# A change to a kernel

A Trainium2 kernel in raw Bass. Each change is traced through the code before it is run; then its result is given, and at the end why.

## The inputs

From the reference program:

~~~python
kernel_name = 'mk_seq_postln_d1_jaxref_r4_38a46f'
~~~

The reference program's inputs, by name, type and shape:

~~~text
L0_attn_hidden_states: float32 [2, 2048, 256]
L0_attn_Wq: float32 [256, 1024]
L0_attn_Wk: float32 [256, 128]
L0_attn_Wv: float32 [256, 128]
L0_attn_Wo: float32 [512, 256]
L0_ffn_fast_b: float32 [16, 16]
L0_ffn_w_fc: float32 [1024, 256]
L0_ffn_w_proj: float32 [256, 1024]
L0_ffn_u: float32 [1024, 16]
L0_ffn_v: float32 [16, 256]
L0_ffn_gate: float32 []
~~~

## The kernel

This version passes the check below. Parts that the changes do not touch are left out, as marked.

~~~python
from contextlib import ExitStack
import numpy as np
import concourse.bass as bass
from concourse import mybir
F32 = mybir.dt.float32
F32R = mybir.dt.float32r
ALU = mybir.AluOpType
ACT = mybir.ActivationFunctionType
AX_X = mybir.AxisListType.X
P = 128
BATCH, SEQ, HID = 2, 2048, 256
HEADS, KVH, D = 8, 2, 64
ROT = D // 4
FFN, RANK = 1024, 16
EPS = 1e-5
CHUNK = 512
NCH = SEQ // CHUNK
PAIRS = HEADS // 2
UNITS = NCH * PAIRS
STEPS = SEQ // P
HC = HID // P
KEYCH = SEQ // CHUNK
TILES = CHUNK // P
MAXES = 2 * TILES * KEYCH
# ... lines 25 to 30 stand in the diff
AHEAD = 3
PRIME = 4
def done(n):
    return n + PRIME
def attention_steps(eng, emit):
    for k in range(HEAD):
        emit(0, k)
    with eng.Fori(0, NCH - 1) as c:
        for k in range(HEAD, HEAD + PAIRS * STEPS):
            emit(c, k)
    for k in range(HEAD, PAIRS * STEPS):
        emit(NCH - 1, k)
def first(c, p):
# ... lines 44 to 50 stand in the diff
            return ctx.enter_context(nc.sbuf_tensor(name, shape, dt))
        def ps(name, shape):
            return ctx.enter_context(nc.psum_tensor(name, shape, F32))
        def sem(name):
            return ctx.enter_context(nc.semaphore(name))
        wqg_sb = sb("wqg_sb", [P, HC, 2 * HEADS * D])
        wk_sb = sb("wk_sb", [P, HC, P])
        wv_sb = sb("wv_sb", [P, HC, P])
        wo_sb = sb("wo_sb", [P, PAIRS, HID])
        wfcT = sb("wfcT", [P, HC, FFN])
        wpT = sb("wpT", [P, JT, HID], F32R)
        wp_scale = sb("wp_scale", [P, HID])
        ident = sb("ident", [P, P])
# ... lines 64 to 81 stand in the diff
        max8 = sb("max8", [P, 2 * TILES])
        mrow = sb("mrow", [2 * TILES, P], F32R)
        oge = sb("oge", [P, 3, CHUNK])
        o_sb, g_sb, e_sb = oge[:, 0, :], oge[:, 1, :], oge[:, 2, :]
        stats = sb("stats", [P, TILES, 6])
        mv = sb("mv", [P, TILES, 2])
        var_eps = sb("var_eps", [P, TILES])
# ... lines 89 to 125 stand in the diff
        q_ready = sem("q_ready")
        v_ready = sem("v_ready")
        max_ready = sem("max_ready")
# ... lines 129 to 136 left out
        ffn1_ready = sem("ffn1_ready")
        ffn2_ready = sem("ffn2_ready")
        PE_SEMS = [q_ready, v_ready, max_ready, mt_ready, scores_ready, pv_done, den_ready, gate_ready,
# ... lines 140 to 146 stand in the diff
        attn_copied = sem("attn_copied")
        x1t_copied = sem("x1t_copied")
# ... lines 149 to 151 left out
        ACT_SEMS = [q_copied, v_copied, *rounded, probs_ready, gate_copied, o_copied, attn_copied,
# ... lines 153 to 167 left out
        DVE_SEMS = [maxed, max8_done, m_copied, sum_b, den_used, recip_done, ln_chain, res_done, sq_split, y2_summed,
                    y2_done, var_ready, x1_done, post_done]
# ... lines 170 to 204 stand in the diff
            cols = slice(hd * CHUNK, (hd + 1) * CHUNK)
            total, part = acc[:, p % 2, cols], probs[:, k % RING, cols]
            if t == 1:
                eng.wait_ge(probs_ready, done(n + 1))
                eng.wait_ge(den_ready, done(b * UNITS + c * PAIRS + p - 1))
                ops.tensor_tensor(total, probs[:, (k - 1) % RING, cols], part, ALU.add).then_inc(summed, 2)
            elif t > 1:
                eng.wait_ge(probs_ready, done(n + 1))
                eng.wait_ge(summed, done(n))
                ops.tensor_tensor(total, total, part, ALU.add).then_inc(summed, 1)
        block = ctx.enter_context(nc.Block())
        @block.sync
# ... lines 217 to 257 stand in the diff
            def place_max(b, c, p):
                sp.wait_ge(m_copied, done(b * UNITS + c * PAIRS + p + 1))
                sp.dma_start(raw_words(qb[D:D + 1, p % PAIRS, :, :]), raw_words(mrow[:, :])).then_inc(m_placed, 16)
            def step(b):
# ... lines 262 to 290 stand in the diff
                    n = b * NCH + c
                    if c == 0:
                        sp.wait_ge(og_step, done(2 * UNITS * (b + 1)))
                    sp.wait_ge(res_done, done(n * TILES))
                    sp.dma_start(xres, x_tiles[:, n, :, :]).then_inc(xres_loaded, 16)
                load_residual(0)
                with sp.If(b < BATCH - 1):
                    sp.wait_ge(gate_ready, done((b + 1) * UNITS))
                    sp.dma_start(xT_sb[:, :, :], xT_v[:, :, SEQ:2 * SEQ]).then_inc(xT_loaded, 16)
                load_residual(1)
                for c in range(NCH):
                    n = b * NCH + c
                    sp.wait_ge(post_done, done(n + 1))
                    sp.dma_start(out_tiles[:, n, :, :], yout).then_inc(y_stored, 16)
                    if c + 2 < NCH:
                        load_residual(c + 2)
            sp.wait_ge(y_stored, 16 * (BATCH * NCH + 1))
        @block.tensor
# ... lines 309 to 315 stand in the diff
                mm = nc.tensor.matmul(sc[:, j // 2, (j % 2) * HID:(j % 2 + 1) * HID],
                                      uT_sb[:, j * P:(j + 1) * P], bv_sb, start=True, stop=True)
            mm.then_inc(setup_pe, 1)
            pe.wait_ge(setup_dve, 1)
            banks = [mx[:, 0, :], mx[:, 1, :], ob[:, :], misc[:, :]]
            for h in range(HC):
                for j in range(JT):
                    tr = nc.tensor.transpose(banks[2 * h + j // 4][:, (j % 4) * P:(j % 4 + 1) * P],
                                             wfc_w[:, j, h * P:(h + 1) * P], ident[:, :])
            tr.then_inc(setup_pe, 1)
            pe.wait_ge(setup_dve, 2)
            for j in range(JT):
                for h in range(HC):
                    tr = nc.tensor.transpose(sc[:, j // 2, (j % 2) * HID + h * P:(j % 2) * HID + (h + 1) * P],
                                             wp_w[:, h, j * P:(j + 1) * P], ident[:, :])
# ... lines 331 to 337 stand in the diff
            def project(w, col, chunk, semaphore):
                for h in range(HC):
                    mm = nc.tensor.matmul(misc[:, :], w[:, h, col:col + P],
                                          xT_sb[:, h, bass.ds(chunk * CHUNK, CHUNK)],
                                          start=(h == 0), stop=(h == HC - 1))
                mm.then_inc(semaphore, 1)
            def v_group(g, b):
                for i in range(TILES):
                    tile = g * TILES + i
                    for h in range(HC):
                        mm = nc.tensor.matmul(sc[:, g, i * P:(i + 1) * P], xT_sb[:, h, tile * P:(tile + 1) * P],
                                              wv_sb[:, h, :], start=(h == 0), stop=(h == HC - 1))
                mm.then_inc(v_ready, 1)
            def row_max(b, c, p, j):
# ... lines 352 to 359 stand in the diff
                                 start=True, stop=True).then_inc(max_ready, 1)
            def max_transpose(b, c, p):
                pe.wait_ge(max8_done, done(b * UNITS + c * PAIRS + p + 1))
                nc.tensor.transpose(misc[0:2 * TILES, 0:P], max8[:, :], ident[:, :]).then_inc(mt_ready, 1)
            def scores(b, c, k):
                p, t = k // STEPS, k % STEPS
                n = (b * UNITS + c * PAIRS) * STEPS + k
                keys, kv = slice(t * P, (t + 1) * P), p % PAIRS // 2
                if t == 0:
                    pe.wait_ge(m_placed, 16 * (b * UNITS + c * PAIRS + p + 2))
                pe.wait_ge(probs_ready, done(n - 1))
                for hd in range(2):
                    nc.tensor.matmul(sc[:, 2 * (k % 2) + hd, :], ka[:, kv, keys], qa[:, p % PAIRS, hd, :],
                                     start=True, stop=False)
                for hd in range(2):
                    mm = nc.tensor.matmul(sc[:, 2 * (k % 2) + hd, :], kb[0:D + 1, kv, keys],
                                          qb[0:D + 1, p % PAIRS, hd, :], start=False, stop=True)
                mm.then_inc(scores_ready, 1)
            def weighted_v(b, c, k):
# ... lines 379 to 382 left out
                if t == 0:
                    pe.wait_ge(o_copied, done(b * UNITS + c * PAIRS + p))
                for hd in range(2):
                    mm = nc.tensor.matmul(ob[hd * D:(hd + 1) * D, :], v_sb[:, t, kv * D:(kv + 1) * D],
                                          probs[:, k % RING, hd * CHUNK:(hd + 1) * CHUNK],
                                          start=(t == 0), stop=(t == STEPS - 1))
                mm.then_inc(pv_done, 1)
            def denominators(b, c, p):
# ... lines 391 to 393 left out
                for hd in range(2):
                    mm = nc.tensor.matmul(misc[hd * D:(hd + 1) * D, :], ones[:, :],
                                          acc[:, p % 2, hd * CHUNK:(hd + 1) * CHUNK], start=True, stop=True)
                mm.then_inc(den_ready, 1)
            def step(b):
                def emit(c, k):
# ... lines 400 to 422 left out
                    if t == 9:
                        if has_q(c, p):
                            pe.wait_ge(q_copied, done(b * STAGES + c * PAIRS + PRO + p + 1))
# ... lines 426 to 434 left out
            def output_projection(n, c):
                pe.wait_ge(attn_copied, done(n * HC))
                for h in range(HC):
                    for p in range(PAIRS):
                        mm = nc.tensor.matmul(sc[:, h, :], wo_sb[:, p, h * P:(h + 1) * P],
                                              og[:, c * PAIRS + p, :], start=(p == 0), stop=(p == PAIRS - 1))
                    mm.then_inc(attn_ready, 1)
            def output_transposes(n):
                pe.wait_ge(attn_copied, done((n + 1) * HC))
                pe.wait_ge(res_done, done(n * TILES))
# ... lines 445 to 450 left out
            def x1_transposes(n, x1):
                pe.wait_ge(x1_done, done((n + 1) * TILES))
# ... lines 453 to 457 left out
            def ffn_up(n):
                pe.wait_ge(x1t_copied, done((n + 1) * HC))
                for j in range(JT):
                    if j >= 2:
                        pe.wait_ge(relu_done, done(n * JT + j - 1))
                    for h in range(HC):
                        mm = nc.tensor.matmul(mx[:, j % 2, :], wfcT[:, h, j * P:(j + 1) * P], x1T[:, h, :],
                                              start=(h == 0), stop=(h == HC - 1))
                    mm.then_inc(ffn1_ready, 1)
            def ffn_down(n):
                pe.wait_ge(sq_split, done((n + 1) * JT))
                pe.wait_ge(y2_done, done(n * TILES))
                for i in range(TILES):
                    bank = (ob if i < 2 else misc)[:, (i % 2) * HID:(i % 2 + 1) * HID]
                    for j in range(JT):
                        for part in (sq_high, sq_low):
                            mm = nc.tensor.matmul(bank, part[:, j, i * P:(i + 1) * P], wpT[:, j, :],
                                                  start=(j == 0 and part is sq_high),
                                                  stop=(j == JT - 1 and part is sq_low))
                    if i % 2:
                        mm.then_inc(ffn2_ready, 1)
# ... lines 479 to 499 stand in the diff
                max_transpose(b, 0, 0)
                for j in range(4, LEAD):
                    row_max(b, 0, 1, j)
                pe.wait_ge(v_copied, done((b + 1) * TILES))
                scores(b, 0, 0)
                attention_steps(pe, step(b))
                pe.wait_ge(gate_copied, done((b + 1) * UNITS))
# ... lines 507 to 511 left out
                for c in range(NCH):
# ... lines 513 to 516 left out
                    if c + 2 < NCH:
                        if c + 2 == NCH - 1:
                            pe.wait_ge(og_step, done(2 * UNITS * (b + 1)))
# ... lines 520 to 522 left out
        def _(act):
            for s in ACT_SEMS:
                act.sem_inc(s, PRIME)
            act.wait_ge(setup_pe, 1)
            nc.scalar.copy(bv_sb, misc[0:RANK, 0:HID]).then_inc(setup_act, 1)
            act.wait_ge(setup_pe, 3)
            for h in range(HC):
                for q, bank in enumerate(([mx[:, 0, :], mx[:, 1, :]], [ob[:, :], misc[:, :]])[h]):
                    last = nc.scalar.copy(wfcT[:, h, q * CHUNK:(q + 1) * CHUNK], bank)
            last.then_inc(setup_act, 1)
            act.wait_ge(setup_pe, 4)
            for q in range(4):
# ... lines 535 to 550 stand in the diff
                               sc[:, g, :].rearrange("p (a c) -> p a c", a=TILES)).then_inc(v_copied, 1)
            def copy_o(b, c, p):
                unit = b * UNITS + c * PAIRS + p
                act.wait_ge(pv_done, done((unit + 1) * STEPS))
                act.wait_ge(og_step, done(2 * unit))
                nc.scalar.copy(o_sb, ob[:, :]).then_inc(o_copied, 1)
            def step(b):
                def emit(c, k):
                    p, t = k // STEPS, k % STEPS
                    unit = b * UNITS + c * PAIRS + p
                    n = (b * UNITS + c * PAIRS) * STEPS + k
# ... lines 562 to 565 left out
                    nc.scalar.activation(probs[:, k % RING, :].rearrange("p (h n) -> p h n", h=2),
                                         sc[:, 2 * (k % 2):2 * (k % 2) + 2, :], ACT.Exp,
                                         scale=float(D) ** -0.5).then_inc(probs_ready, 1)
# ... lines 569 to 582 stand in the diff
                for h in range(HC):
                    act.wait_ge(attn_ready, done(n * HC + h + 1))
                    nc.scalar.copy(attnT[:, h, :], sc[:, h, :]).then_inc(attn_copied, 1)
# ... lines 586 to 588 left out
            def copy_x1(n):
                act.wait_ge(ffn1_ready, done(n * JT))
                for h in range(HC):
                    act.wait_ge(x1t_ready, done(n * HC + h + 1))
                    nc.scalar.copy(x1T[:, h, :], mx[:, h, :]).then_inc(x1t_copied, 1)
            def relu(n, j):
                act.wait_ge(sq_split, done(n * JT + j + 1 - len(relu_ring)))
                act.wait_ge(ffn1_ready, done(n * JT + j + 1))
                nc.scalar.activation(relu_ring[j % 4], mx[:, j % 2, :], ACT.Relu).then_inc(relu_done, 1)
            def round_square(n, j):
                if j == 0:
                    act.wait_ge(ffn2_ready, done(2 * n))
                act.wait_ge(squared, done(n * JT + j + 1))
# ... lines 602 to 614 stand in the diff
                deviation(2 * b * NCH)
                copy_attention(b * NCH + 1)
# ... lines 617 to 632 left out
        def _(pool):
            for s in POOL_SEMS:
                pool.sem_inc(s, PRIME)
            def gated(b, c, p):
                unit = b * UNITS + c * PAIRS + p
                pool.wait_ge(recip_done, done(PARTS * (unit + 1)))
                nc.gpsimd.tensor_tensor(e_sb, e_sb, g_sb, ALU.mult).then_inc(og_step, 1)
                pool.wait_ge(og_step, done(2 * unit + 1))
                pool.wait_ge(o_copied, done(unit + 1))
                nc.gpsimd.tensor_tensor(og[:, c * PAIRS + p, :], o_sb, e_sb, ALU.mult)\
                  .then_inc(og_step, 1)
            def step(b):
                def emit(c, k):
                    p, t = k // STEPS, k % STEPS
                    add_exponentials(pool, nc.gpsimd, b, c, k, 0, sum_a)
# ... lines 648 to 666 stand in the diff
                    n = b * NCH + c
                    for j in range(JT):
                        pool.wait_ge(relu_done, done(n * JT + j + 1))
                        square = relu_ring[j % 4]
                        nc.gpsimd.tensor_tensor(square, square, square, ALU.mult).then_inc(squared, 1)
        @block.vector
        def _(dve):
# ... lines 674 to 680 stand in the diff
                chain[0] += 1
# ... lines 682 to 688 stand in the diff
            link(nc.vector.tensor_scalar(full[:, JT:JT + HC], full[:, JT:JT + HC], 1.0 / FFN, 1e-5, ALU.mult, ALU.max))
            nc.vector.tensor_scalar(half, full, 0.5, None, ALU.mult)
            link(nc.vector.tensor_scalar(neg, full, -0.5, None, ALU.mult))
            def ternary(dst, w, q):
                times = (full[:, q:q + 1], ALU.mult) if q < JT else (None, ALU.bypass)
                nc.vector.tensor_scalar(dst, w, half[:, q:q + 1], times[0], ALU.is_gt, times[1])
                return nc.vector.tensor_scalar(w, w, neg[:, q:q + 1], times[0], ALU.is_lt, times[1])
            for j in range(JT):
# ... lines 697 to 703 stand in the diff
            dve.wait_ge(setup_pe, 2)
            for j in range(JT):
                last = nc.vector.scalar_tensor_tensor(
                    out=wfc_w[:, j, :], in0=sc[:, j // 2, (j % 2) * HID:(j % 2 + 1) * HID],
                    scalar=gate_sb[:, 0:1], in1=wfc_w[:, j, :], op0=ALU.mult, op1=ALU.add)
            last.then_inc(setup_dve, 1)
            nc.vector.tensor_tensor(wp_w, wp_w, wp_nat, ALU.subtract).then_inc(setup_dve, 1)
            def reduce_max(b, c, p, j):
                unit = b * UNITS + c * PAIRS + p
# ... lines 713 to 715 left out
                column = j % (2 * TILES) * KEYCH + j // (2 * TILES)
# ... lines 717 to 730 left out
            def fold_denominator(b, c, p):
# ... lines 732 to 734 left out
                nc.vector.scalar_tensor_tensor(out=e_sb, in0=e_sb, scalar=1.0, in1=misc[:, :],
                                               op0=ALU.add, op1=ALU.mult).then_inc(den_used, 1)
# ... lines 737 to 763 left out
            LN_LINKS = 2 * TILES + 2
            setup_links = chain[0]
            def variances(count, src):
                base = setup_links + count * LN_LINKS
                end = TILES - 1
                nc.vector.bn_stats(stats[:, 0, :], src[:, 0, :]).then_inc(ln_chain, 1)
                for i in range(end):
                    dve.wait_ge(ln_chain, done(base + 2 * i + 1))
                    nc.vector.bn_stats(stats[:, i + 1, :], src[:, i + 1, :]).then_inc(ln_chain, 1)
                    nc.vector.bn_aggr(mv[:, i, :], stats[:, i, :]).then_inc(ln_chain, 1)
                dve.wait_ge(ln_chain, done(base + 2 * end + 1))
                nc.vector.tensor_scalar_add(var_eps[:, 0:end], mv[:, 0:end, 1], EPS).then_inc(ln_chain, 1)
                nc.vector.bn_aggr(mv[:, end, :], stats[:, end, :]).then_inc(ln_chain, 1)
                dve.wait_ge(ln_chain, done(base + 2 * TILES + 1))
                nc.vector.tensor_scalar_add(var_eps[:, end:TILES], mv[:, end:TILES, 1], EPS).then_inc(var_ready, 1)
            def normalise(count, src, dst, signal):
# ... lines 780 to 782 left out
                for i in range(TILES):
                    last = nc.vector.tensor_scalar(dst[:, i, :], src[:, i, :], mv[:, i, 0:1], rstd[:, i:i + 1],
                                                   ALU.subtract, ALU.mult)
                    if signal is not None:
                        last.then_inc(signal, 1)
                return last
            def first_norm(n, c, count):
                dve.wait_ge(xres_loaded, 16 * (n + 1))
                for i in range(TILES):
                    if i % 2 == 0:
                        dve.wait_ge(tr_ready, done(2 * n + i // 2 + 1))
                    nc.vector.tensor_tensor(y1[:, i, :], sc[:, 2 + i // 2, (i % 2) * HID:(i % 2 + 1) * HID],
                                            xres[:, i, :], ALU.add).then_inc(res_done, 1)
                dve.wait_ge(res_done, done((n + 1) * TILES))
                variances(count, y1)
                normalise(count, y1, x1s[c % 2], x1_done)
            def second_sum(n, c, count):
                for i in range(TILES):
                    if i % 2 == 0:
                        dve.wait_ge(ffn2_ready, done(2 * n + i // 2 + 1))
                    bank = (ob if i < 2 else misc)[:, (i % 2) * HID:(i % 2 + 1) * HID]
                    nc.vector.tensor_tensor(y2[:, i, :], bank, wp_scale[:, :], ALU.mult).then_inc(y2_done, 1)
                for i in range(TILES):
                    dve.wait_ge(y2_done, done(n * TILES + i + 1))
                    last = nc.vector.tensor_tensor(y2[:, i, :], y2[:, i, :], x1s[c % 2][:, i, :], ALU.add)
                last.then_inc(y2_summed, 1)
                dve.wait_ge(y2_summed, done(n + 1))
                variances(count, y2)
            def second_norm(n, count):
                dve.wait_ge(y_stored, 16 * (n + 1))
                normalise(count, y2, yout, None).then_inc(post_done, 1)
            def split_square(n, j):
                dve.wait_ge(sq_rounded, done(n * JT + j + 1))
# ... lines 816 to 825 stand in the diff
                for j in range(LEAD):
# ... lines 827 to 833 stand in the diff
                    reciprocal(b, NCH - 1, PAIRS - 1, q)
                count = 2 * NCH * b
# ... lines 836 to 847 left out
                second_norm((b + 1) * NCH - 1, count + 2 * NCH - 1)
def has_q(c, p):
# ... lines 850 to 877 stand in the diff
    aps = {k: nc.dram_tensor(f"in_{k}", v.shape, mybir.dt.from_np(v.dtype), kind="ExternalInput").ap()
           for k, v in arrays.items()}
    out = nc.dram_tensor("out_y", (BATCH * SEQ, HID), F32, kind="ExternalOutput").ap()
    layer_kernel(nc, out=out, **aps)
    r = _run(nc, [{f"in_{k}": v for k, v in arrays.items()}], core_ids=[0])
    return r.results[0]["out_y"].reshape(BATCH, SEQ, HID)
~~~

## The check

Each version is built for the chip and then run in the instruction-level simulator with its race detector on. The run must end, and the outputs must be finite and agree with the reference within bounds. A version can fail by a data race, a semaphore race, a deadlock, NaN or inf, wrong values, a read of memory that it has not written, or a refusal by the build. The simulator fills memory that was never written with NaN and refuses most reads of bytes that still belong to an earlier tile.

## Change 1, to the kernel above

~~~diff
--- before.py
+++ after.py
@@ -25,6 +25,7 @@
 JT = FFN // P
 STAGES = NCH + UNITS
 RING = 4
+SLOTS = 4
 LEAD = 12
 HEAD = 8
 PARTS = 4
@@ -44,7 +45,7 @@
     return isinstance(c, int) and c == 0 and p == 0
 def exists(c, p, ahead):
     return not (isinstance(c, int) and c == NCH - 1 and p + ahead >= PAIRS)
-def layer_kernel(nc, x, xT, wq, wk, wv, wo, fast_bT, w_fc, w_proj, uT, v_lr, gate, cos_t, sin_t, ident_in, out):
+def layer_kernel(nc, x, xT, wq, wk, wv, wo, fast_bT, w_fc, w_proj, uT, v_lr, gate, tables, ident_in, out):
     ctx = ExitStack()
     with ctx:
         def sb(name, shape, dt=F32):
@@ -64,18 +65,18 @@
         ones = sb("ones", [P, D])
         gate_sb = sb("gate_sb", [P, 1])
         xT_sb = sb("xT_sb", [P, HC, SEQ])
-        ka = sb("ka", [P, KVH, SEQ], F32R)
-        kb = sb("kb", [P, KVH, SEQ], F32R)
+        kab = sb("kab", [P, 2, KVH, SEQ], F32R)
+        ka = kab[:, 0, :, :]
+        kb = kab[:, 1, :, :]
         v_sb = sb("v_sb", [P, STEPS, P])
         qa = sb("qa", [P, PAIRS, 2, CHUNK], F32R)
         qb = sb("qb", [P, PAIRS, 2, CHUNK], F32R)
         og = sb("og", [P, UNITS, CHUNK])
-        cos_sb = sb("cos_sb", [P, 2, CHUNK])
-        sin_sb = sb("sin_sb", [P, 2, CHUNK])
-        raw = sb("raw", [P, 2, CHUNK])
-        rot = sb("rot", [P, 2, CHUNK])
-        high = sb("high", [P, 2, CHUNK], F32R)
-        low = sb("low", [P, 2, CHUNK], F32R)
+        tables_sb = sb("tables_sb", [P, 2, 2, CHUNK])
+        raw_sb = sb("raw_sb", [P, 2, CHUNK])
+        rot_sb = sb("rot_sb", [P, 2, CHUNK])
+        high_sb = sb("high_sb", [P, 2, CHUNK], F32R)
+        low_sb = sb("low_sb", [P, 2, CHUNK], F32R)
         probs = sb("probs", [P, RING, 2 * CHUNK])
         acc = sb("acc", [P, 2, 2 * CHUNK])
         maxp = sb("maxp", [P, 2, MAXES])
@@ -89,37 +90,47 @@
         std = sb("std", [P, TILES])
         rstd = sb("rstd", [P, TILES])
         scales = sb("scales", [P, 3, JT + HC])
+        probs_halves = probs[:, :, :].rearrange("p r (h n) -> p r h n", h=2)
+        acc_halves = acc[:, :, :].rearrange("p r (h n) -> p r h n", h=2)
+        table = [tables_sb[:, i, :, :] for i in range(2)] + [probs_halves[:, i, :, :] for i in range(2)]
+        raw = [raw_sb[:, i, :] for i in range(2)] + [probs_halves[:, 2, i, :] for i in range(2)]
+        rot = [rot_sb[:, i, :] for i in range(2)] + [probs_halves[:, 3, i, :] for i in range(2)]
+        high = [high_sb[:, i, :] for i in range(2)] + [acc_halves[:, i, 0, :].bitcast(F32R) for i in range(2)]
+        low = [low_sb[:, i, :] for i in range(2)] + [acc_halves[:, i, 1, :].bitcast(F32R) for i in range(2)]
         attnT = probs[:, 0, :].rearrange("p (h n) -> p h n", h=HC)
         y1 = probs[:, 1, :].rearrange("p (i c) -> p i c", c=HID)
         x1s = [probs[:, 2 + i, :].rearrange("p (i c) -> p i c", c=HID) for i in range(2)]
-        x1T = low[:, :, :].bitcast(F32)
+        x1T = low_sb[:, :, :].bitcast(F32)
         y2 = oge[:, 0:2, :].rearrange("p a (b c) -> p (a b) c", c=HID)
         xres = acc[:, 0, :].rearrange("p (i c) -> p i c", c=HID)
         yout = acc[:, 1, :].rearrange("p (i c) -> p i c", c=HID)
-        relu_ring = [raw[:, 0, :], raw[:, 1, :], high[:, 0, :].bitcast(F32), high[:, 1, :].bitcast(F32)]
+        relu_ring = [raw[0], raw[1], high[0].bitcast(F32), high[1].bitcast(F32)]
         sq_high = qa[:, :, :, :].rearrange("p a h n -> p (a h) n")
         sq_low = qb[:, :, :, :].rearrange("p a h n -> p (a h) n")
         wfc_nat = og[:, 0:4, :].rearrange("p a (b c) -> p (a b) c", c=HID)
         wfc_w = og[:, 4:8, :].rearrange("p a (b c) -> p (a b) c", c=HID)
         wp_nat = og[:, 8:12, :].rearrange("p (a b) c -> p a (b c)", a=HC)
         wp_w = og[:, 12:16, :].rearrange("p (a b) c -> p a (b c)", a=HC)
-        uT_sb = probs[0:RANK, 0, :]
-        v_lr_sb = probs[0:RANK, 1, 0:HID]
-        fbT_sb = probs[0:RANK, 2, 0:RANK]
-        bv_sb = probs[0:RANK, 3, 0:HID]
+        spare = oge[:, :, :].rearrange("p a n -> p (a n)")
+        uT_sb = spare[0:RANK, 0:FFN]
+        v_lr_sb = spare[0:RANK, FFN:FFN + HID]
+        bv_sb = spare[0:RANK, FFN + HID:FFN + 2 * HID]
+        fbT_sb = maxp[0:RANK, 0, 0:RANK]
         sc = ps("sc", [P, 4, CHUNK])
         mx = ps("mx", [P, 2, CHUNK])
         ob = ps("ob", [P, CHUNK])
         misc = ps("misc", [P, CHUNK])
+        ffn_loaded = sem("ffn_loaded")
         weights_loaded = sem("weights_loaded")
         setup_pe = sem("setup_pe")
         setup_act = sem("setup_act")
         setup_dve = sem("setup_dve")
         ones_set = sem("ones_set")
+        rot_cleared = sem("rot_cleared")
         xT_loaded = sem("xT_loaded")
-        tables_loaded = [sem(f"tables_loaded{i}") for i in range(2)]
-        rot_placed = [sem(f"rot_placed{i}") for i in range(2)]
-        placed = [sem(f"placed{i}") for i in range(2)]
+        tables_loaded = [sem(f"tables_loaded{i}") for i in range(SLOTS)]
+        rot_placed = [sem(f"rot_placed{i}") for i in range(SLOTS)]
+        placed = [sem(f"placed{i}") for i in range(SLOTS)]
         m_placed = sem("m_placed")
         xres_loaded = sem("xres_loaded")
         y_stored = sem("y_stored")
@@ -140,7 +151,7 @@
                    attn_ready, tr_ready, x1t_ready, ffn1_ready, ffn2_ready]
         q_copied = sem("q_copied")
         v_copied = sem("v_copied")
-        rounded = [sem(f"rounded{i}") for i in range(2)]
+        rounded = [sem(f"rounded{i}") for i in range(SLOTS)]
         probs_ready = sem("probs_ready")
         gate_copied = sem("gate_copied")
         o_copied = sem("o_copied")
@@ -170,35 +181,44 @@
         sum_a = sem("sum_a")
         og_step = sem("og_step")
         squared = sem("squared")
-        rope_step = [sem(f"rope_step{i}") for i in range(2)]
-        low_done = [sem(f"low_done{i}") for i in range(2)]
+        rope_step = [sem(f"rope_step{i}") for i in range(SLOTS)]
+        low_done = [sem(f"low_done{i}") for i in range(SLOTS)]
         POOL_SEMS = [sum_a, og_step, squared, *rope_step, *low_done]
         x_tiles = x.rearrange("(n i p) c -> p n i c", p=P, i=TILES)
         out_tiles = out.rearrange("(n i p) c -> p n i c", p=P, i=TILES)
         xT_v = xT.rearrange("(h p) t -> p h t", p=P)
-        def occurrence(b, s_const, c=0):
-            return b * (STAGES // 2) + c * (PAIRS // 2) + s_const // 2
-        FRONT = [("q", 0)] + [("k", n) for n in range(NCH)] + [("q", u) for u in range(1, AHEAD)]
+        FRONT = [("q", 0, 0, "dve"), ("k", 0, 1, "pool"), ("k", 1, 2, "dve"), ("k", 2, 3, "pool"),
+                 ("k", 3, 0, "dve"), ("q", 1, 1, "pool"), ("q", 2, 0, "pool")]
         PRO = len(FRONT)
-        def rope(eng, s_const, b, c=0):
-            par, i = s_const % 2, occurrence(b, s_const, c)
-            eng.wait_ge(rot_placed[par], 64 * (i + 1))
-            eng.wait_ge(tables_loaded[par], 32 * (i + 1))
-            eng.tensor_tensor(raw[:, par, :], raw[:, par, :], cos_sb[:, par, :], ALU.mult)\
-               .then_inc(rope_step[par], 1)
-            eng.tensor_tensor(rot[:, par, :], rot[:, par, :], sin_sb[:, par, :], ALU.mult)\
-               .then_inc(rope_step[par], 1)
-        def rope_add(eng, s_const, b, c=0):
-            par, i = s_const % 2, occurrence(b, s_const, c)
-            eng.wait_ge(rope_step[par], done(3 * i + 2))
-            eng.tensor_tensor(raw[:, par, :], raw[:, par, :], rot[:, par, :], ALU.add)\
-               .then_inc(rope_step[par], 1)
-        def rope_low(eng, s_const, b, c=0):
-            par, i = s_const % 2, occurrence(b, s_const, c)
-            eng.wait_ge(rounded[par], done(i + 1))
-            eng.wait_ge(placed[par], 96 * (i + 1))
-            eng.tensor_tensor(low[:, par, :], raw[:, par, :], high[:, par, :].bitcast(F32), ALU.subtract)\
-               .then_inc(low_done[par], 1)
+        per_batch = [sum(f[2] == slot for f in FRONT) + (UNITS - AHEAD + slot) // 2 * (slot < 2) for slot in range(SLOTS)]
+        def front(s):
+            return FRONT[s][2], sum(f[2] == FRONT[s][2] for f in FRONT[:s])
+        def behind(p, c):
+            slot = (p + 1) % 2
+            return slot, sum(f[2] == slot for f in FRONT) + c * (PAIRS // 2) + p // 2
+        def uses(stage, b):
+            return b * per_batch[stage[0]] + stage[1]
+        def placed_before(stage, b, more=0):
+            slot, local = stage
+            local = local + more
+            k_at = [f[0] for f in FRONT if f[2] == slot].index("k")
+            k_counted = not isinstance(local, int) or local > k_at
+            return 96 + 96 * local - 32 * k_counted + b * (96 * per_batch[slot] - 32)
+        def rope(eng, stage, b):
+            slot, i = stage[0], uses(stage, b)
+            eng.wait_ge(rot_placed[slot], 32 * (i + 1))
+            eng.wait_ge(tables_loaded[slot], 16 * (i + 1))
+            eng.tensor_tensor(raw[slot], raw[slot], table[slot][:, 0, :], ALU.mult).then_inc(rope_step[slot], 1)
+            eng.tensor_tensor(rot[slot], rot[slot], table[slot][:, 1, :], ALU.mult).then_inc(rope_step[slot], 1)
+        def rope_add(eng, stage, b):
+            slot, i = stage[0], uses(stage, b)
+            eng.wait_ge(rope_step[slot], done(3 * i + 2))
+            eng.tensor_tensor(raw[slot], raw[slot], rot[slot], ALU.add).then_inc(rope_step[slot], 1)
+        def rope_low(eng, stage, b):
+            slot, i = stage[0], uses(stage, b)
+            eng.wait_ge(rounded[slot], done(i + 1))
+            eng.wait_ge(placed[slot], placed_before(stage, b))
+            eng.tensor_tensor(low[slot], raw[slot], high[slot].bitcast(F32), ALU.subtract).then_inc(low_done[slot], 1)
         def add_exponentials(eng, ops, b, c, k, hd, summed):
             p, t = k // STEPS, k % STEPS
             n = (b * UNITS + c * PAIRS) * STEPS + k
@@ -217,41 +237,41 @@
         def _(sp):
             sp.sem_inc(m_placed, 16)
             sp.sem_inc(y_stored, 16)
-            for par in range(2):
-                sp.sem_inc(placed[par], 96)
+            for slot in range(SLOTS):
+                sp.sem_inc(placed[slot], 96)
             for dst, src in (
+                    (ident[:, :], ident_in), (gate_sb[:, :], gate), (uT_sb, uT), (v_lr_sb, v_lr), (fbT_sb, fast_bT),
                     (wfc_nat, w_fc.rearrange("(j p) c -> p j c", p=P)),
-                    (wp_nat, w_proj.rearrange("(h p) j -> p h j", p=P)),
-                    (uT_sb, uT), (v_lr_sb, v_lr), (fbT_sb, fast_bT), (gate_sb[:, :], gate), (ident[:, :], ident_in),
+                    (wp_nat, w_proj.rearrange("(h p) j -> p h j", p=P))):
+                sp.dma_start(dst, src).then_inc(ffn_loaded, 16)
+            sp.dma_start(xT_sb[:, :, :], xT_v[:, :, 0:SEQ]).then_inc(xT_loaded, 16)
+            for dst, src in (
                     (wqg_sb[:, :, :], wq.rearrange("(h p) n -> p h n", p=P)),
                     (wk_sb[:, :, :], wk.rearrange("(h p) n -> p h n", p=P)),
                     (wv_sb[:, :, :], wv.rearrange("(h p) n -> p h n", p=P)),
                     (wo_sb[:, :, :], wo.rearrange("(h p) n -> p h n", p=P))):
                 sp.dma_start(dst, src).then_inc(weights_loaded, 16)
-            sp.dma_start(xT_sb[:, :, :], xT_v[:, :, 0:SEQ]).then_inc(xT_loaded, 16)
-            def tables(s_const, b, chunk, c=0):
-                par, i = s_const % 2, occurrence(b, s_const, c)
-                sp.wait_ge(low_done[par], done(i))
-                for dst, src in ((cos_sb, cos_t), (sin_sb, sin_t)):
-                    sp.dma_start(dst[:, par, :], src[:, bass.ds(chunk * CHUNK, CHUNK)])\
-                      .then_inc(tables_loaded[par], 16)
-            def swap_rows(s_const, b, c=0):
-                par, h = s_const % 2, ROT // 2
-                sp.wait_ge(q_copied, done(b * STAGES + c * PAIRS + s_const + 1))
-                for base in (0, D):
-                    for to, frm in ((base, base + h), (base + h, base)):
-                        sp.dma_start(rot[to:to + h, par, :], raw[frm:frm + h, par, :])\
-                          .then_inc(rot_placed[par], 16)
-            def place(s_const, b, targets, c=0):
-                par, i = s_const % 2, occurrence(b, s_const, c)
-                sp.wait_ge(low_done[par], done(i + 1))
+            def load_tables(stage, b, chunk):
+                slot = stage[0]
+                sp.wait_ge(low_done[slot], done(uses(stage, b)))
+                sp.dma_start(table[slot], tables[:, bass.ds(chunk, 1), :, :].rearrange("p a b n -> p (a b) n"))\
+                  .then_inc(tables_loaded[slot], 16)
+            def swap_rows(stage, number, b):
+                slot = stage[0]
+                sp.wait_ge(q_copied, done(b * STAGES + number + 1))
+                for to, frm in ((0, 4), (4, 0)):
+                    sp.dma_start(rot[slot][to::8], raw[slot][frm::8]).then_inc(rot_placed[slot], 16)
+            def place(stage, b, targets):
+                slot = stage[0]
+                sp.wait_ge(low_done[slot], done(uses(stage, b) + 1))
                 for part, hd, dst in targets:
-                    sp.dma_start(raw_words(dst), raw_words(part[hd * D:(hd + 1) * D, par, :]))\
-                      .then_inc(placed[par], 16)
+                    src = raw_words(part[slot][hd * D:(hd + 1) * D])
+                    if len(dst.shape) == 3:
+                        src = src.unsqueeze(1).broadcast_to([D, 2, CHUNK])
+                    sp.dma_start(raw_words(dst), src).then_inc(placed[slot], 16)
             def k_targets(n):
                 keys = slice(n * CHUNK, (n + 1) * CHUNK)
-                return [t for g in range(KVH) for t in (
-                    (high, g, ka[0:D, g, keys]), (low, g, ka[D:P, g, keys]), (high, g, kb[0:D, g, keys]))]
+                return [t for g in range(KVH) for t in ((high, g, kab[0:D, :, g, keys]), (low, g, ka[D:P, g, keys]))]
             def q_targets(slot):
                 return [t for hd in range(2) for t in (
                     (high, hd, qa[0:D, slot, hd, :]), (high, hd, qa[D:P, slot, hd, :]), (low, hd, qb[0:D, slot, hd, :]))]
@@ -262,29 +282,42 @@
                 def emit(c, k):
                     p, t = k // STEPS, k % STEPS
                     unit = b * UNITS + c * PAIRS + p
-                    s_const = NCH + AHEAD + p
                     if t == 2 and has_q(c, p):
-                        tables(s_const, b, c + (p + AHEAD) // PAIRS, c)
+                        load_tables(behind(p, c), b, c + (p + AHEAD) // PAIRS)
                     if t == 6 and has_q(c, p):
-                        swap_rows(s_const, b, c)
+                        swap_rows(behind(p, c), PRO + c * PAIRS + p, b)
                     if t == 14 and has_q(c, p):
-                        place(s_const, b, q_targets((p + AHEAD) % PAIRS), c)
+                        place(behind(p, c), b, q_targets((p + AHEAD) % PAIRS))
                     if t == 13 and exists(c, p, 1):
                         place_max(b, c, p + 1)
                 return emit
             with sp.Fori(0, BATCH) as b:
                 sp.wait_ge(ones_set, 3)
                 sp.wait_ge(post_done, done(b * NCH))
-                chunk_of = [n if what == "k" else 0 for what, n in FRONT]
-                tables(0, b, 0)
-                tables(1, b, 0)
-                swap_rows(0, b)
-                for s, (what, n) in enumerate(FRONT):
-                    if s + 1 < PRO:
-                        swap_rows(s + 1, b)
-                    place(s, b, k_targets(n) if what == "k" else q_targets(n))
-                    if s + 2 < PRO:
-                        tables(s + 2, b, chunk_of[s + 2])
+                def front_tables(s):
+                    load_tables(front(s), b, FRONT[s][1] if FRONT[s][0] == "k" else 0)
+                def front_swap(s):
+                    swap_rows(front(s), s, b)
+                def front_place(s):
+                    what, n = FRONT[s][0:2]
+                    place(front(s), b, k_targets(n) if what == "k" else q_targets(n))
+                for s in range(SLOTS):
+                    front_tables(s)
+                for s in range(SLOTS):
+                    front_swap(s)
+                front_place(0)
+                front_tables(4)
+                front_swap(4)
+                front_place(1)
+                front_tables(5)
+                front_place(2)
+                front_swap(5)
+                front_place(3)
+                front_place(4)
+                front_tables(6)
+                front_swap(6)
+                front_place(5)
+                front_place(6)
                 place_max(b, 0, 0)
                 attention_steps(sp, step(b))
                 def load_residual(c):
@@ -309,7 +342,7 @@
         def _(pe):
             for s in PE_SEMS:
                 pe.sem_inc(s, PRIME)
-            pe.wait_ge(weights_loaded, 16 * 11)
+            pe.wait_ge(ffn_loaded, 16 * 7)
             nc.tensor.matmul(misc[0:RANK, 0:HID], fbT_sb, v_lr_sb, start=True, stop=True).then_inc(setup_pe, 1)
             pe.wait_ge(setup_act, 1)
             for j in range(JT):
@@ -331,7 +364,7 @@
             pe.wait_ge(setup_act, 2)
             pe.wait_ge(ones_set, 3)
             for i in range(2):
-                mm = nc.tensor.matmul(misc[i * D:(i + 1) * D, 0:HID], ones[:, :], acc[:, 0, 0:HID],
+                mm = nc.tensor.matmul(misc[i * D:(i + 1) * D, 0:HID], ones[:, :], wp_scale[:, :],
                                       start=True, stop=True)
             mm.then_inc(setup_pe, 1)
             pe.wait_ge(setup_act, 3)
@@ -352,8 +385,8 @@
                 kc, hd, st = j // (2 * TILES), j // TILES % 2, j % TILES
                 unit = b * UNITS + c * PAIRS + p
                 if j == 0 and not first(c, p):
-                    s = NCH + p
-                    pe.wait_ge(placed[s % 2], 96 * (occurrence(b, s, c) + 2))
+                    stage = behind(p - AHEAD, c)
+                    pe.wait_ge(placed[stage[0]], placed_before(stage, b, 1))
                 pe.wait_ge(maxed, done(unit * MAXES + j - 1))
                 nc.tensor.matmul(mx[:, j % 2, :], qa[:, p % PAIRS, hd, st * P:(st + 1) * P],
                                  ka[:, p % PAIRS // 2, kc * CHUNK:(kc + 1) * CHUNK],
@@ -479,21 +512,30 @@
             with pe.Fori(0, BATCH) as b:
                 pe.wait_ge(xT_loaded, 16 * (b + 1))
                 pe.wait_ge(post_done, done(b * NCH))
-                for s, (what, n) in enumerate(FRONT):
+                pe.wait_ge(weights_loaded, 16 * 4)
+                def front_project(s):
+                    what, n = FRONT[s][0:2]
                     pe.wait_ge(q_copied, done(b * STAGES + s))
                     if what == "k":
                         project(wk_sb, 0, n, q_ready)
                     else:
                         project(wqg_sb, n * P, 0, q_ready)
-                    if s in (1, 2, 3, 4):
-                        v_group(s - 1, b)
-                for n in range(KEYCH):
-                    s = FRONT.index(("k", n))
+                def front_maxima(n):
+                    s = [f[0:2] for f in FRONT].index(("k", n))
                     if n == 0:
-                        pe.wait_ge(placed[0], 96 * (occurrence(b, 0) + 2))
-                    pe.wait_ge(placed[s % 2], 96 * (occurrence(b, s) + 2))
+                        pe.wait_ge(placed[0], placed_before(front(0), b, 1))
+                    pe.wait_ge(placed[FRONT[s][2]], placed_before(front(s), b, 1))
                     for j in range(2 * TILES * n, 2 * TILES * (n + 1)):
                         row_max(b, 0, 0, j)
+                front_project(0)
+                for s in range(1, PRO - 2):
+                    front_project(s)
+                    v_group(s - 1, b)
+                front_project(PRO - 2)
+                front_maxima(0)
+                front_project(PRO - 1)
+                for n in range(1, KEYCH):
+                    front_maxima(n)
                 for j in range(4):
                     row_max(b, 0, 1, j)
                 pe.wait_ge(q_copied, done(b * STAGES + PRO))
@@ -535,16 +577,20 @@
                 nc.scalar.copy(wpT[:, 2 * q:2 * q + 2, :], sc[:, q, :].rearrange("p (a c) -> p a c", a=2))
             last = nc.scalar.copy(wp_scale[:, :], misc[:, 0:HID])
             last.then_inc(setup_act, 1)
-            def copy_stage(s_const, b, c=0):
-                par, i = s_const % 2, occurrence(b, s_const, c)
-                act.wait_ge(q_ready, done(b * STAGES + c * PAIRS + s_const + 1))
-                act.wait_ge(low_done[par], done(i))
-                nc.scalar.copy(raw[:, par, :], misc[:, :]).then_inc(q_copied, 1)
-            def round_stage(s_const, b, c=0):
-                par, i = s_const % 2, occurrence(b, s_const, c)
-                act.wait_ge(rope_step[par], done(3 * i + 3))
-                act.wait_ge(placed[par], 96 * (i + 1))
-                nc.scalar.copy(high[:, par, :], raw[:, par, :]).then_inc(rounded[par], 1)
+            def copy_stage(stage, number, b):
+                slot = stage[0]
+                if slot >= 2:
+                    act.wait_ge(rot_cleared, b + 1)
+                act.wait_ge(q_ready, done(b * STAGES + number + 1))
+                act.wait_ge(low_done[slot], done(uses(stage, b)))
+                nc.scalar.copy(raw[slot], misc[:, :]).then_inc(q_copied, 1)
+            def round_stage(stage, b):
+                slot = stage[0]
+                if slot >= 2:
+                    act.wait_ge(y_stored, 16 * (NCH * b + 1))
+                act.wait_ge(rope_step[slot], done(3 * uses(stage, b) + 3))
+                act.wait_ge(placed[slot], placed_before(stage, b))
+                nc.scalar.copy(high[slot], raw[slot]).then_inc(rounded[slot], 1)
             def copy_v(g, b):
                 act.wait_ge(v_ready, done(b * TILES + g + 1))
                 nc.scalar.copy(v_sb[:, g * TILES:(g + 1) * TILES, :],
@@ -569,14 +615,14 @@
                     if t == 0 and not first(c, p):
                         copy_o(b, c, p - 1)
                     if t == 6 and has_q(c, p):
-                        copy_stage(PRO + p, b, c)
+                        copy_stage(behind(p, c), PRO + c * PAIRS + p, b)
                     if t == 10:
                         act.wait_ge(gate_ready, done(unit + 1))
                         act.wait_ge(og_step, done(2 * unit))
                         nc.scalar.activation(e_sb, misc[:, :], ACT.Exp, scale=-1.0)
                         nc.scalar.copy(g_sb, misc[:, :]).then_inc(gate_copied, 1)
                     if t == 11 and has_q(c, p):
-                        round_stage(PRO + p, b, c)
+                        round_stage(behind(p, c), b)
                 return emit
             def copy_attention(n):
                 act.wait_ge(tr_ready, done(2 * n))
@@ -602,13 +648,15 @@
                 nc.scalar.copy(sq_high[:, j, :], relu_ring[j % 4]).then_inc(sq_rounded, 1)
             with act.Fori(0, BATCH) as b:
                 act.wait_ge(post_done, done(b * NCH))
-                copy_stage(0, b)
-                for s in range(PRO):
-                    if s + 1 < PRO:
-                        copy_stage(s + 1, b)
-                    if 1 <= s + 1 <= TILES:
-                        copy_v(s, b)
-                    round_stage(s, b)
+                copy_stage(front(0), 0, b)
+                copy_stage(front(1), 1, b)
+                for s in range(2, PRO):
+                    if s - 2 < TILES:
+                        copy_v(s - 2, b)
+                    copy_stage(front(s), s, b)
+                    round_stage(front(s - 2), b)
+                round_stage(front(PRO - 2), b)
+                round_stage(front(PRO - 1), b)
                 attention_steps(act, step(b))
                 copy_o(b, NCH - 1, PAIRS - 1)
                 copy_attention(b * NCH)
@@ -648,19 +696,20 @@
                     if t == 7 and not first(c, p):
                         gated(b, c, p - 1)
                     if t == 8 and has_q(c, p):
-                        rope(nc.gpsimd, PRO + p, b, c)
+                        rope(nc.gpsimd, behind(p, c), b)
                     if t == 9 and has_q(c, p):
-                        rope_add(nc.gpsimd, PRO + p, b, c)
+                        rope_add(nc.gpsimd, behind(p, c), b)
                     if t == 12 and has_q(c, p):
-                        rope_low(nc.gpsimd, PRO + p, b, c)
+                        rope_low(nc.gpsimd, behind(p, c), b)
                 return emit
             with pool.Fori(0, BATCH) as b:
                 pool.wait_ge(post_done, done(b * NCH))
-                for s in range(2, PRO):
-                    rope(nc.gpsimd, s, b)
-                    rope_add(nc.gpsimd, s, b)
-                    rope_low(nc.gpsimd, s, b)
                 pool.wait_ge(y_stored, 16 * (NCH * b + 1))
+                for s in range(PRO):
+                    if FRONT[s][3] == "pool":
+                        rope(nc.gpsimd, front(s), b)
+                        rope_add(nc.gpsimd, front(s), b)
+                        rope_low(nc.gpsimd, front(s), b)
                 attention_steps(pool, step(b))
                 gated(b, NCH - 1, PAIRS - 1)
                 with pool.Fori(0, NCH) as c:
@@ -674,7 +723,7 @@
             for s in DVE_SEMS:
                 dve.sem_inc(s, PRIME)
             nc.vector.memset(kb[D:D + 1, :, :].bitcast(F32), 1.0).then_inc(ones_set, 1)
-            nc.vector.memset(rot[:, :, :], 0.0).then_inc(ones_set, 1)
+            nc.vector.memset(rot_sb[:, :, :], 0.0).then_inc(ones_set, 1)
             nc.vector.memset(ones[:, :], 1.0).then_inc(ones_set, 1)
             chain = [0]
             def link(ins):
@@ -682,7 +731,7 @@
                 ins.then_inc(ln_chain, 1)
                 dve.wait_ge(ln_chain, done(chain[0]))
             full, half, neg = scales[:, 0, :], scales[:, 1, :], scales[:, 2, :]
-            dve.wait_ge(weights_loaded, 16 * 11)
+            dve.wait_ge(ffn_loaded, 16 * 7)
             nc.vector.tensor_reduce(full[:, 0:JT], wfc_nat, AX_X, ALU.add, apply_absolute_value=True)
             link(nc.vector.tensor_reduce(full[:, JT:JT + HC], wp_nat, AX_X, ALU.add, apply_absolute_value=True))
             nc.vector.tensor_scalar(full[:, 0:JT], full[:, 0:JT], 1.0 / HID, 1e-5, ALU.mult, ALU.max)
@@ -697,7 +746,7 @@
                 last = ternary(wfc_w[:, j, :], wfc_nat[:, j, :], j)
             for h in range(HC):
                 last = ternary(wp_w[:, h, :], wp_nat[:, h, :], JT + h)
-                last = nc.vector.tensor_scalar(acc[:, 0, h * P:(h + 1) * P], ident[:, :],
+                last = nc.vector.tensor_scalar(wp_scale[:, h * P:(h + 1) * P], ident[:, :],
                                                full[:, JT + h:JT + h + 1], None, ALU.mult)
             link(last)
             link(nc.vector.tensor_tensor(wfc_w, wfc_w, wfc_nat, ALU.subtract))
@@ -816,10 +865,14 @@
                 nc.vector.tensor_tensor(sq_low[:, j, :], relu_ring[j % 4], sq_high[:, j, :].bitcast(F32),
                                         ALU.subtract).then_inc(sq_split, 1)
             with dve.Fori(0, BATCH) as b:
-                for s in range(2):
-                    rope(nc.vector, s, b)
-                    rope_add(nc.vector, s, b)
-                    rope_low(nc.vector, s, b)
+                nc.vector.memset(probs[:, 3, :], 0.0).then_inc(rot_cleared, 1)
+                for s in range(PRO):
+                    if FRONT[s][3] == "dve":
+                        rope(nc.vector, front(s), b)
+                        rope_add(nc.vector, front(s), b)
+                        if FRONT[s][2] >= 2:
+                            dve.wait_ge(y_stored, 16 * (NCH * b + 1))
+                        rope_low(nc.vector, front(s), b)
                 for j in range(MAXES):
                     reduce_max(b, 0, 0, j)
                 final_max(b, 0, 0)
@@ -827,7 +880,6 @@
                     reduce_max(b, 0, 1, j)
                     if j == 3:
                         copy_max(b, 0, 0)
-                dve.wait_ge(y_stored, 16 * (NCH * b + 1))
                 attention_steps(dve, step(b))
                 fold_denominator(b, NCH - 1, PAIRS - 1)
                 for q in range(PARTS):
@@ -850,28 +902,34 @@
     return not (isinstance(c, int) and c == NCH - 1 and p >= 1)
 def raw_words(ap):
     return ap.bitcast(F32)
+def head_order():
+    half, rest = ROT // 2, list(range(ROT, D))
+    order = []
+    for i in range(half):
+        order += [i] + rest[6 * i:6 * i + 3] + [half + i] + rest[6 * i + 3:6 * i + 6]
+    return np.array(order)
 def rotary_tables():
     inv = (np.float32(1) / np.power(10000.0, np.arange(0, ROT, 2) / ROT).astype(np.float32)).astype(np.float32)
     angle = (np.arange(SEQ, dtype=np.float32)[None, :] * inv[:, None]).astype(np.float64)
     cos, sin = np.ones((P, SEQ), np.float32), np.zeros((P, SEQ), np.float32)
-    h = ROT // 2
     for base in (0, D):
-        cos[base:base + h] = cos[base + h:base + 2 * h] = np.cos(angle)
-        sin[base:base + h] = -np.sin(angle)
-        sin[base + h:base + 2 * h] = np.sin(angle)
-    return cos, sin
+        first_half, second_half = slice(base, base + D, 8), slice(base + 4, base + D, 8)
+        cos[first_half] = cos[second_half] = np.cos(angle)
+        sin[first_half], sin[second_half] = -np.sin(angle), np.sin(angle)
+    return np.stack([t.reshape(P, NCH, CHUNK) for t in (cos, sin)], axis=2)
 def kernel(**inputs):
     import concourse.bacc as _bacc
     from concourse.bass_utils import run_bass_kernel_spmd as _run
     a = {k: np.asarray(v) for k, v in inputs.items()}
     x = a["L0_attn_hidden_states"].reshape(BATCH * SEQ, HID)
-    cos, sin = rotary_tables()
+    order = head_order()
+    columns = np.concatenate([h * D + order for h in range(HEADS)] + [np.arange(HEADS * D, 2 * HEADS * D)])
     arrays = {
-        "x": x, "xT": x.T, "wq": a["L0_attn_Wq"], "wk": a["L0_attn_Wk"], "wv": a["L0_attn_Wv"],
+        "x": x, "xT": x.T, "wq": a["L0_attn_Wq"][:, columns], "wk": a["L0_attn_Wk"][:, columns[:KVH * D]], "wv": a["L0_attn_Wv"],
         "wo": a["L0_attn_Wo"], "fast_bT": a["L0_ffn_fast_b"].T, "w_fc": a["L0_ffn_w_fc"],
         "w_proj": a["L0_ffn_w_proj"], "uT": a["L0_ffn_u"].T, "v_lr": a["L0_ffn_v"],
         "gate": np.broadcast_to(a["L0_ffn_gate"].reshape(1, 1), (P, 1)),
-        "cos_t": cos, "sin_t": sin, "ident_in": np.eye(P, dtype=np.float32),
+        "tables": rotary_tables(), "ident_in": np.eye(P, dtype=np.float32),
     }
     arrays = {k: np.ascontiguousarray(v) for k, v in arrays.items()}
     nc = _bacc.Bacc("TRN2", target_bir_lowering=False, num_devices=1)
~~~

### Trace

1. Hunks in order.
 - Constants: SLOTS = 4; `layer_kernel` takes one `tables` input.
 - SBUF: ka and kb become views of kab; tables_sb, raw_sb, rot_sb, high_sb, low_sb replace the old staging tiles.
 - Views: stage slots 2 and 3 alias probs (tables in rings 0 and 1, raw in 2, rot in 3) and acc (high, low). uT, v_lr, bv move to oge, fbT to maxp.
 - Semaphores: ffn_loaded and rot_cleared are new; tables_loaded, rot_placed, placed, rounded, rope_step, low_done get four entries.
 - Helpers: FRONT with slot and engine, per_batch, front, behind, uses, placed_before, rope, rope_add, rope_low.
 - SP: primes, load order, load_tables, strided swap_rows, place with a broadcast, a hand-ordered front.
 - PE: waits of 7 and 4 loads; wp_scale as rhs; front_project and front_maxima.
 - ACT: copy_stage, round_stage, front loop with rounds two stages behind.
 - Pool and DVE: front stages by FRONT's engine; a memset of probs ring 3; moved y_stored waits.
 - Host: head_order, tables, permuted columns.

2. Setup loads. Do the counts agree? ident, gate, uT, v_lr, fbT, wfc_nat, wp_nat are seven DMAs on ffn_loaded, and PE and DVE wait `16 * 7`. wqg, wk, wv, wo are four, and PE waits `16 * 4` before projecting. uT, v_lr and bv fill spare columns 0 to 1536, which is all of oge; each half of maxp has 32 columns, fbT uses 16. ACT first writes oge in the attention steps, behind PE's setup.

3. wp_scale as scratch. DVE writes the diagonals, PE reads them after its setup_dve waits, and ACT overwrites them only behind setup_pe 4, which the reading matmul raises. The order holds.

4. placed arithmetic. A q stage places six DMAs (96), a k stage now four (64). Slot 0 holds q0, k3, q2; slot 1 holds k0, q1; slots 2 and 3 hold k1 and k2. per_batch is 3+6=9, 2+7=9, 1, 1. For q1, `behind(-2, 0)` gives slot 1, local 2-1=1; with more=1 the wait is 96+192-32=256, and the supply is 96+64+96=256. For q2: slot 0, local 3-1=2, wait 96+288-32=352, supply 96+96+64+96=352. A middle trip, c=1, p=0: slot 0, local 3+2-2=3, which is unit 4's own placement. Consistent.

5. Aliases in batch 1. Can slot 3 overwrite yout? `act.wait_ge(y_stored, 16 * (NCH * b + 1))` stands before high for slots of 2 and up; Pool waits likewise before its stages and DVE before its low. Table loads stand behind `post_done, done(b * NCH)`. The ring-3 memset reaches swap_rows through rot_cleared, copy_stage and q_copied. The exp into ring 2 follows scores, and scores follow front_maxima, which wait for slots 2 and 3 to be placed. These hold.

6. Host ordering. Position 8i carries i and 8i+4 carries 8+i; swaps `to::8` from 0 and 4 move 16 partitions each, matching the tables' slices of step 8. q and k are permuted alike, so scores keep their value. The DMA's partition step lies in dim 0; the Trainium skill on DMA objects to partition steps in later dims, so that warning does not apply. The doubled source broadcast is allowed there, since a source may repeat.

7. The ACT front loop, unrolled from
 `for s in range(2, PRO): if s - 2 < TILES: copy_v(s - 2, b); copy_stage(front(s), s, b); round_stage(front(s - 2), b)`.
 Order: copy0, copy1, v0, copy2, round0, v1, copy3, round1, v2, copy4, round2, v3, copy5, round3, copy6, round4, then round5, round6.
 Does each copy's low_done wait depend only on rounds already issued?

8. Early trips, b=0, prime 4. copy0 to copy3 are local 0 on their slots and wait low_done ≥ 4, met by the prime. copy4 is slot 0 local 1 and waits low_done[0] ≥ 5. That is low0 on DVE, which waits rounded[0] ≥ 5 from round0, issued earlier on ACT. copy5 is slot 1 local 1, waits low_done[1] ≥ 5, which is low1 on Pool behind round1, also earlier. SP has loaded tables 0 to 3 and swapped 0 to 3, so nothing blocks there; place0, tables4, swap4 follow copy4.

9. Last trip, s=6. front(6) is `FRONT[6][2]` = 0 and the count of slot 0 in FRONT[:6], which is s=0 and s=4, so (0, 2). uses is 2. copy6 therefore executes `act.wait_ge(low_done[slot], done(uses(stage, b)))` as low_done[0] ≥ 6. After low0 the value is 5. The sixth must come from the low of stage 4, front(4) = (0, 1), on DVE.
 That rope_low executes `eng.wait_ge(rounded[slot], done(i + 1))` with i=1: rounded[0] ≥ 6. rounded[0] has 4 from the prime and 1 from round0, so 5. The sixth increment is `.then_inc(rounded[slot], 1)` in round_stage(front(4)), the instruction after copy6 in ACT's own stream.

10. Could another increment break the cycle? low_done[0] is raised only in rope_low; the next slot-0 user is stage 6, whose rope is on Pool and needs rot_placed from swap6, which needs copy6. rounded[0] is raised only in round_stage. ACT's stream is sequential, since the wait stands in front of the copy, and round4 cannot pass it. So ACT waits on DVE and DVE waits on ACT, on every schedule, in batch 0.

11. Other engines then stall too: SP stops at place4 (low_done[0] ≥ 6), and PE goes no further than front_maxima(3), because k3 is never placed. Pool finishes stage 5 at the latest only if round5 ran, and it did not. No exit remains.

12. Weighing. Load counts, placed totals, the aliases over probs and acc, and the permutation showed no fault in the lines traced. The slot-0 reuse by q2, only two stages after k3 while rounding lags two stages and comes after the copy, closes a cycle. It is met in the first batch's front before any output exists and does not depend on timing. Forecast: the run stops with ACT at copy6 and DVE at the low of stage 4 waiting on each other.

Verdict before the run: it deadlocks (chance of passing: 3 in 100).

### Result

The version deadlocked.

~~~text
DeadlockException: Deadlock detected!
simulate(): machine quiescent with 7 timeline(s) still parked — deadlock:
  Core 0: ACT waits for PE, PE waits for DVE, DVE waits for ACT.
  The program has branches, so an instruction said to be still to come may never run.
  Core 0: ACT is stuck at I-3957 (RegisterAlu, just before kernel.py:586): q_ready (Sem123) is 10 and must be >= 11. PE I-519 (Matmult, kernel.py:373) adds 1 on each pass of its loop, and PE is stuck in that loop at I-600; 11 more instructions would add to it.
  Core 0: PE is stuck at I-600 (Matmult, kernel.py:391): maxed (Sem150) is 4 and must be >= 5. DVE I-6821 (TensorReduce, kernel.py:766) would add 1, but comes 4 instructions after I-6808, where DVE is stuck; 255 more instructions would add to it.
  Core 0: DVE is stuck at I-6808 (RegisterAlu, just before kernel.py:221): rounded0 (Sem138) is 5 and must be >= 6. ACT I-3899 (TensorCopy, kernel.py:593) adds 1 on each pass of its loop, and ACT is stuck in that loop at I-3957; 4 more instructions would add to it.
  Core 0: PL is stuck at I-5666 (RegisterAlu, just before kernel.py:221): rounded1 (Sem139) is 5 and must be >= 6. ACT I-3912 (TensorCopy, kernel.py:593) adds 1 on each pass of its loop, and ACT is stuck in that loop at I-3957; 4 more instructions would add to it.
  Core 0: SP is stuck at I-160 (DMACopy, kernel.py:271): low_done0 (Sem171) is 5 and must be >= 6. PL I-5691 (TensorTensor, kernel.py:221) would add 1, but comes 10 instructions after I-5666, where PL is stuck; 4 more instructions would add to it.
~~~

## Trying a fix

Step 9 found the misplaced round4: DVE lacks rounded0 6. ACT parks in copy6 earlier, at q_ready 10 of 11, because PE's front_maxima(0) needs maxed 5 from DVE. Both cycles need round4 before copy6; swapping the two loop lines supplies it and keeps PE's order.

~~~diff
--- before.py
+++ after.py
@@ -654,6 +654,6 @@
                     if s - 2 < TILES:
                         copy_v(s - 2, b)
+                    round_stage(front(s - 2), b)
                     copy_stage(front(s), s, b)
-                    round_stage(front(s - 2), b)
                 round_stage(front(PRO - 2), b)
                 round_stage(front(PRO - 1), b)
~~~

Round4 needs copy4, swap4 and DVE's rope of stage 4, all issued before copy6. Low4 then frees DVE for the maxima, PE reaches the last projection, and copy6 finds low_done0 at 6. Earlier rounds likewise need only copies two stages back, and no count changes. The remaining risk is a race or wrong value in the new probs and acc aliases, hidden so far by the stop; the printed waits appear to order them. Chance of passing: 85 in 100.

The patched version passed the check.

The run confirms that the swap ends the stall and shows no second fault; the patched version was not run on a chip. The patch cures the fault but adds more order than needed: rounds 0 to 3 now also stand before copies 2 to 5, which gives up issuing those copies ahead of those rounds. ACT's front order of copies and rounds is thereby the same as before the change, while the four slots stay. Moving round4 alone in front of copy6 is the narrower place; it was not run. The races that the forecast feared in the probs and acc aliases did not appear.

## Why change 1 failed

The rule is the code's: each engine's stream meets its waits in order, so a round that a copy's waits depend on, even through other engines, must be issued before that copy. The old ACT loop put one copy ahead of each round, so round4 already stood before copy6, and PE projected all seven stages before any maxima. A chip would hang as well, since the Trainium skill's page on debugging hangs lists unsatisfiable semaphore waits as a cause (not run there).

The trace in hindsight. The forecast of a deadlock was right. Steps 7 and 9 decided it: round4 stands behind copy6, and DVE's low of stage 4 needs it. The patched version passed once each round stood before the copy two stages later.
Step 11, "PE goes no further than front_maxima(3), because k3 is never placed", holds only as a bound and gives the wrong reason: PE stops already in `front_maxima(0)`.
Step 10, "ACT waits on DVE", and step 12, "waiting on each other", are false of the stall: the cycle runs through PE. The `low_done[0]` wait that steps 9, 10 and 12 rest on comes later in `copy_stage` and was not reached, though it would deadlock too.
Step 8, "place0, tables4, swap4 follow copy4", is false for the first two: only swap4 waits for `q_copied` of stage 4.
Step 2, "ACT first writes oge in the attention steps", is false too: `bv_sb` now lies in oge, and ACT copies into it during setup; this has no part in the stall.
SP's stop at place4, and Pool's at the low of stage 5, are confirmed.

To carry over. When a staging pipeline is deepened and one engine's copies are issued ahead of its rounds, unroll the trips, the last ones included. For each copy, follow every wait in code order through the other engines' streams and check that none needs a round issued after that copy.
